# A change to a kernel

A Trainium2 kernel in Tile for eight cores. Each change is traced through the code before it is run; then its result is given, and at the end why.

## The inputs

From the reference program:

~~~python
kernel_name = 'mk_decoder_preln_d1_seqx_r2_2489bd'
~~~

The reference program's inputs, by name, type and shape, before any split over the cores:

~~~text
x: bfloat16 [8, 100, 512]
ctx_1024: bfloat16 [8, 722, 512]
L0_attn_Wi: bfloat16 [512, 512]
L0_attn_bi: bfloat16 [512]
L0_attn_Wg: bfloat16 [512, 512]
L0_attn_bg: bfloat16 [512]
L0_attn_Wo: bfloat16 [512, 512]
L0_attn_bo: bfloat16 [512]
L0_xattn_gamma_media: bfloat16 [512]
L0_xattn_beta_media: bfloat16 [512]
L0_xattn_gamma_lat: bfloat16 [512]
L0_xattn_beta_lat: bfloat16 [512]
L0_xattn_Wq: bfloat16 [512, 1024]
L0_xattn_bq: bfloat16 [1024]
L0_xattn_Wkv: bfloat16 [512, 2048]
L0_xattn_bkv: bfloat16 [2048]
L0_xattn_Wo: bfloat16 [1024, 512]
L0_xattn_bo: bfloat16 [512]
L0_ffn_Wr: bfloat16 [512, 8]
L0_ffn_br: bfloat16 [8]
L0_ffn_W1: bfloat16 [8, 512, 2048]
L0_ffn_W2: bfloat16 [8, 2048, 512]
~~~

## The kernel

This version passes the check below. Parts that the changes do not touch are left out, as marked.

~~~python
import numpy as np
import concourse.bass as bass
import concourse.tile as tile
from concourse.libnrt import PhysicalAddress, get_dma_mask_from_physical
from concourse.replica_groups import logical_to_physical_core_id
from concourse import mybir
BF = mybir.dt.bfloat16
F32 = mybir.dt.float32
U32 = mybir.dt.uint32
A = mybir.AluOpType
AF = mybir.ActivationFunctionType
X = mybir.AxisListType.X
ALL = ("core_a", "core_b", "hbm")
EPS = 1e-5
T, D, M, H, DH, FF, E = 100, 512, 722, 8, 128, 2048, 8
CAP = 128
def input_shard_spec():
    return {
        "x": (ALL, None, None),
        "ctx_1024": (ALL, None, None),
        "L0_ffn_W1": (("core_b", "hbm"), None, None),
        "L0_ffn_W2": (("core_b", "hbm"), None, None),
    }
def kernel(tc, ins, outs):
# ... lines 25 to 50 left out
    ):
        cnt = [0]
        def big(tag):
            cnt[0] += 1
            return psb.tile([128, 512], F32, name=f"{tag}{cnt[0]}", tag=tag)
        def mm():
            cnt[0] += 1
            return psm.tile([128, 512], F32, name=f"mm{cnt[0]}", tag="mm")
        def mmb():
            cnt[0] += 1
            return psm.tile([128, 1024], BF, name=f"mb{cnt[0]}", tag="mm")
        def W(shape, name, dt=BF):
            return wp.tile(shape, dt, name=name)
        def S(shape, name, dt=F32):
            return sp.tile(shape, dt, name=name)
        early_cm = tc.sbuf_pool(name="early", bufs=1)
        ep = early_cm.__enter__()
        def EW(shape, name, dt=BF):
            return ep.tile(shape, dt, name=name)
        man_cm = tc.manual_schedule(engines={mybir.EngineType.PE, mybir.EngineType.DVE, mybir.EngineType.Activation, mybir.EngineType.SP, mybir.EngineType.Pool})
        man_cm.__enter__()
        def load(dst, src):
            nc.sync.dma_start(out=dst, in_=src)
        def row(n):
            return ins[n][:].unsqueeze(0)
        def cols(n, d0, sz):
            return ins[n][d0:d0 + sz * 128].rearrange("(c p) -> c p", p=128)
# ... lines 78 to 102 left out
        def small(dst, src):
            nc.gpsimd.dma_start(out=dst, in_=src)
# ... lines 105 to 130 left out
        idb = cbt[:, 0:128]
        tri = cbt[:, 128:256]
        iota1 = cbt[:, 256:512]
        idf = cft[:, 0:128]
        iota8 = cft[:, 128:136]
        colid = cft[:, 136:152]
        def more_small():
            small(rows[0:1, 1024:1536], row("L0_attn_bo"))
            small(prow_b[0:4, :], cols("L0_xattn_gamma_lat", 0, 4))
            small(prow_b[4:8, :], cols("L0_xattn_beta_lat", 0, 4))
            small(prow_b[8:16, :], cols("L0_xattn_bq", 0, 8))
            small(prow_b[16:24, :], cols("L0_xattn_bkv", 1024, 8))
            small(rows[0:1, 1536:2048], row("L0_xattn_bo"))
# ... lines 144 to 149 left out
        V = W([128, 7, H, 129], "V")
        onesd = W([128, 128], "onesd", F32)
        sende = S([T, 16], "sende", U32)
        def memsets():
            nc.gpsimd.memset(cT[:, :, M:768], 0.0)
            nc.gpsimd.memset(lnT[:, :, T:128], 0.0)
            nc.gpsimd.memset(V[:, :, :, 128:129], 1.0)
            nc.gpsimd.memset(onesd[:], -1.0 / D)
        nc.scalar.preload_act_table(AF.Exp)
        def warm(n):
            pw = mm()
            for _ in range(n):
                nc.tensor.matmul(pw[:], lhsT=ones[:], rhs=wz[:], start=True, stop=True)
        def ln_stats(src, name, k1=1.0, k2=EPS):
            st = S([T, 6], name + "_st")
            mv = S([T, 2], name + "_mv")
            r = S([T, 1], name + "_r")
            nc.vector.bn_stats(st[:], src)
            nc.vector.bn_aggr(mv[:], st[:])
            ve = S([T, 1], name + "_ve")
            nc.vector.tensor_scalar(ve[:], mv[:, 1:2], k1, k2, A.mult, A.add)
            nc.gpsimd.tensor_tensor(r[:], ve[:], nhalf[:T, 0:1], A.pow)
            return mv, r
        def normalize(dst, src, mv, r):
            nc.vector.tensor_scalar(dst, src, mv[:, 0:1], r[:], A.subtract, A.mult)
# ... lines 175 to 179 left out
        def media_bn(j):
            nc.vector.bn_stats(cst[:nrow[j], j, :], ctx_sb[:nrow[j], j, :])
        def media_aggr(j):
            nc.vector.bn_aggr(cmv[:nrow[j], j, :], cst[:nrow[j], j, :])
        def media_rstd(j0, j1):
            nc.vector.tensor_scalar(cve[:, j0:j1].unsqueeze(2), cmv[:, j0:j1, 1:2], EPS, None, A.add)
            nc.gpsimd.tensor_tensor(cr[:, j0:j1], cve[:, j0:j1], nhalf[:, j0:j1], A.pow)
        def media_norm(j0, j1):
            for j in range(j0, j1):
                rr = nrow[j]
                nc.vector.tensor_scalar(cn[:rr, j, :], ctx_sb[:rr, j, :], cmv[:rr, j, 0:1], cr[:rr, j:j + 1], A.subtract, A.mult)
        def media_T(j0, j1):
# ... lines 192 to 194 left out
            pts = [psb.tile([128, 1024], BF, name=f"mt{cnt[0]}{t}", tag=t) for t in ("sa", "sb")]
# ... lines 196 to 200 left out
            def evac():
                for c in range(4):
                    v = pts[c // 2][:, c % 2 * w:c % 2 * w + c1 - c0]
                    if c < 2:
                        nc.vector.tensor_scalar(cT[:, c, c0:c1], v, gm[:, c:c + 1], bm[:, c:c + 1], A.mult, A.add)
                    else:
                        nc.scalar.activation(cT[:, c, c0:c1], v, AF.Identity, bias=bm[:, c:c + 1], scale=gm[:, c:c + 1])
            return evac
        def transpose_act(src):
            pt = mmb()
            for c in range(4):
                nc.tensor.transpose(pt[:, c * T:(c + 1) * T], src[:, c * 128:(c + 1) * 128], idb[:T, :T])
            return pt
        def vblock(j, n):
            rr = nrow[j]
            p = mm()
            for dc in range(4):
                lh = cT[:, dc, j * 128:j * 128 + rr] if j < 6 else lnT[:, dc, 0:T]
                nc.tensor.matmul(p[:rr, :], lhsT=lh, rhs=wv[:, dc, n * 512:(n + 1) * 512], start=(dc == 0), stop=(dc == 3))
            nc.scalar.copy(V[:rr, j, n * 4:n * 4 + 4, 0:128], p[:rr, :].rearrange("p (h d) -> p h d", h=4))
        xnT = S([128, 4, T], "xnT", BF)
        def proj(wt, bias_off):
            p = mm()
            for c in range(4):
                for dc in range(4):
                    nc.tensor.matmul(p[:, c * T:(c + 1) * T], lhsT=wt[:, dc, c * 128:(c + 1) * 128], rhs=xnT[:, dc, :], start=(dc == 0), stop=False)
                nc.tensor.matmul(p[:, c * T:(c + 1) * T], lhsT=rows[:, bias_off + c * 128:bias_off + (c + 1) * 128], rhs=ones[:, 0:T], start=False, stop=True)
            return p
# ... lines 229 to 285 left out
        for c in range(4):
            nc.tensor.matmul(po1[:T, :], lhsT=hT[:, c, :], rhs=woT[:, c, :], start=(c == 0), stop=False)
        nc.tensor.matmul(po1[:T, :], lhsT=ones[:, 0:T], rhs=bo2, start=False, stop=True)
        x1 = S([T, D], "x1")
        nc.vector.scalar_tensor_tensor(x1[:], po1[:T, :], -0.5, x_sb[:], A.mult, A.add)
# ... lines 291 to 293 left out
        pb_ = mmb()
        nc.tensor.transpose(pb_[:, 0:24], prow_b[:], idb[:24, :24])
        vblock(5, 0)
        pcol_b = W([128, 24], "pcol_b", F32)
# ... lines 298 to 305 left out
        for c in range(4):
            nc.tensor.transpose(ptl[c // 2][:, c % 2 * T:(c % 2 + 1) * T], ln[:, c * 128:(c + 1) * 128], idb[:T, :T])
        for c in range(4):
            src = ptl[c // 2][:, c % 2 * T:(c % 2 + 1) * T]
            if c < 2:
                nc.vector.tensor_scalar(lnT[:, c, 0:T], src, gl[:, c:c + 1], bl[:, c:c + 1], A.mult, A.add)
            else:
                nc.scalar.activation(lnT[:, c, 0:T], src, AF.Identity, bias=bl[:, c:c + 1], scale=gl[:, c:c + 1])
        vblock(4, 1)
        qT = S([128, H, T], "qT", BF)
        def qhalf(hh):
            p = mm()
            for k in range(4):
                h = hh * 4 + k
                for dc in range(4):
                    nc.tensor.matmul(p[:, k * T:(k + 1) * T], lhsT=wq[:, dc, h * 128:(h + 1) * 128], rhs=lnT[:, dc, 0:T], start=(dc == 0), stop=(dc == 3))
            nc.vector.scalar_tensor_tensor(qT[:, hh * 4:hh * 4 + 4, :], p[:, 0:400].rearrange("p (k t) -> p k t", k=4), DH ** -0.5, bqs[:, hh * 4:hh * 4 + 4].unsqueeze(2).to_broadcast([128, 4, T]), A.mult, A.add)
        us = {}
        def u_head(h):
            p = mm()
            for dc in range(4):
                nc.tensor.matmul(p[:, dc * T:(dc + 1) * T], lhsT=wkT[:, h, dc * 128:(dc + 1) * 128], rhs=qT[:, h, :], start=True, stop=True)
            u = rp.tile([128, 4, T], BF, name=f"u{h}", tag="u", bufs=3)
            nc.vector.tensor_copy(u[:], p[:, 0:400].rearrange("p (c t) -> p c t", c=4))
            us[h] = u
        Ps = {}
        def sim_head(h):
            ps = [big("sa"), big("sb")]
            P = rp.tile([128, 7, T], BF, name=f"P{h}", tag="P", bufs=3)
            for g, (c0, c1) in enumerate(((0, 4), (4, 7))):
                for c in range(c0, c1):
                    for dc in range(4):
                        lh = cT[:, dc, c * 128:(c + 1) * 128] if c < 6 else lnT[:, dc, :]
                        nc.tensor.matmul(ps[g][:, (c - c0) * T:(c - c0 + 1) * T], lhsT=lh, rhs=us[h][:, dc, :], start=(dc == 0), stop=(dc == 3))
                v = ps[g][:, 0:(c1 - c0) * T]
                nc.vector.tensor_scalar(v, v, 60.0, -60.0, A.min, A.max)
                nc.scalar.activation(P[:, c0:c1, :].rearrange("p c t -> p (c t)"), v, AF.Exp)
            Ps[h] = P
# ... lines 344 to 347 left out
        def av_head(h):
# ... lines 349 to 355 left out
            if k == 1:
# ... lines 357 to 360 left out
                ob = rp.tile([T, 2, 128], BF, name=f"ob{hp}", tag="ob", bufs=2)
                nc.vector.tensor_tensor(ob[:], pvv[:, :, 0:128], rz.to_broadcast([T, 2, 128]), A.mult)
                obs[hp] = ob
        def attention_flag():
            okz = S([T, H], "okz")
            nc.gpsimd.tensor_scalar(okz[:], rzt[:], 1e-26, None, A.is_ge)
            okw = S([T, H], "okw")
            nc.gpsimd.tensor_scalar(okw[:], rzt[:], 1e16, None, A.is_le)
            nc.gpsimd.tensor_tensor(okz[:], okz[:], okw[:], A.mult)
            nc.gpsimd.tensor_scalar(sende[:, 8:16], okz[:], -1.0, 1.0, A.mult, A.add)
        def ot_pair(hp):
            pt = mmb()
            for k in range(2):
                nc.tensor.transpose(pt[:, k * T:(k + 1) * T], obs[hp][:, k, :], idb[:T, :T])
            nc.vector.tensor_tensor(oT[:, hp * 2:hp * 2 + 2, :], pt[:, 0:200].rearrange("p (k t) -> p k t", k=2), bv[:, hp * 2:hp * 2 + 2].unsqueeze(2).to_broadcast([128, 2, T]), A.add)
        qhalf(0)
        vblock(5, 1)
# ... lines 378 to 383 left out
        x1p = [S([T, D], "x1hi", BF), S([T, D], "x1lo", BF)]
        nc.gpsimd.tensor_copy(x1p[0][:], x1[:])
        nc.gpsimd.tensor_tensor(x1p[1][:], x1[:], x1p[0][:], A.subtract)
        wrf = W([128, 4, E], "wrf", F32)
        nc.gpsimd.tensor_copy(wrf[:], wr_b[:])
        brf = W([128, E], "brf", F32)
        nc.gpsimd.tensor_copy(brf[:], br_b[:])
        wrc = W([128, 4, E], "wrc", F32)
        XS = [slice(0, 128), slice(128, 256), slice(256, 512)]
        allx = [W([T, 8, XS[n].stop - XS[n].start], f"allx{n}") for n in range(3)]
        def allx_chunk(c, b):
            n, o = min(c, 2), (128 if c == 3 else 0)
            return allx[n][:, bass.ds(half * 4 + b, 1), o:o + 128].rearrange("p o d -> p (o d)")
        alle = W([T, 8, 16], "alle", U32)
        cc_cm = tc.collective(replica_groups=[list(range(8))], shared_outs=[a[:] for a in allx] + [alle[:]], sems=4)
        cc = cc_cm.__enter__()
        for h in range(1, 8):
            if h + 1 < 8:
                u_head(h + 1)
            sim_head(h)
            av_head(h - 1)
            if h >= 4 and h % 2 == 0:
                ot_pair(h // 2 - 2)
            if h == 3:
                pidv = nc.vector.partition_id()
            if h == 5:
                pm_ = mm()
                for c in range(4):
                    nc.tensor.matmul(pm_[:, 0:E], lhsT=onesd[:], rhs=wrf[:, c, :], start=(c == 0), stop=(c == 3))
                nc.vector.tensor_tensor(wrc[:], wrf[:], pm_[:, 0:E].unsqueeze(1).to_broadcast([128, 4, E]), A.add)
        px2 = [mm(), mm()]
        C2 = [slice(0, 256), slice(256, 512)]
        def out_proj(n, hs, last=False):
            for h in hs:
                nc.tensor.matmul(px2[n][:T, 0:256], lhsT=oT[:, h, :], rhs=wxo[:, h, C2[n]], start=False, stop=last and h == H - 1)
        for n in range(2):
            nc.tensor.matmul(px2[n][:T, 0:256], lhsT=ones[:, 0:T], rhs=rows[:, 1536 + n * 256:1792 + n * 256], start=True, stop=False)
        for n in range(2):
            for part in x1p:
                nc.tensor.matmul(px2[n][:T, 0:256], lhsT=idb[:T, :T], rhs=part[:, C2[n]], start=False, stop=False)
        ot_pair(2)
        av_head(7)
# ... lines 426 to 429 left out
        for n in range(2):
            out_proj(n, range(6, 8), True)
        x2 = S([T, D], "x2")
        st2 = S([T, 2, 6], "st2")
        nc.scalar.copy(x2[:, C2[0]], px2[0][:T, 0:256])
        nc.vector.tensor_copy(x2[:, C2[1]], px2[1][:T, 0:256])
        for n in range(2):
# ... lines 437 to 441 left out
        r = S([T, 1], "ln2_r")
        nc.gpsimd.tensor_tensor(r[:], ve[:], nhalf[:T, 0:1], A.pow)
        warm(1)
        ptf = [mm(), mm()]
        for c in range(4):
            nc.tensor.transpose(ptf[c // 2][:, c % 2 * T:(c % 2 + 1) * T], x2[:, c * 128:(c + 1) * 128], idf[:T, :T])
        x3T = S([128, 4, T], "x3T")
        for n in range(2):
            nc.scalar.copy(x3T[:, n * 2:n * 2 + 2, :], ptf[n][:, 0:2 * T].rearrange("p (c t) -> p c t", c=2))
        send = [S([T, XS[n].stop - XS[n].start], f"send{n}", BF) for n in range(3)]
        nmr = S([T, 1], "nmr")
        nc.gpsimd.tensor_scalar(nmr[:], mv[:, 0:1], r[:], -1.0, A.mult, A.mult)
        for n in range(3):
            nc.scalar.activation(send[n][:], x2[:, XS[n]], AF.Identity, bias=nmr[:], scale=r[:])
        inc = [None] * 4
        pr = mm()
        for c in range(4):
            nc.tensor.matmul(pr[:T, 0:E], lhsT=x3T[:, c, :], rhs=wrc[:, c, :], start=(c == 0), stop=(c == 3))
        zc = S([T, E], "zc")
        nc.vector.scalar_tensor_tensor(zc[:], pr[:T, 0:E], r[:], brf[:T], A.mult, A.add)
        nc.vector.tensor_scalar(zc[:], zc[:], 16.6355, None, A.min)
        mx = S([T, 8], "mx")
        nc.vector.max(mx[:], zc[:])
        nc.vector.max_index(sende[:, 0:8], mx[:], zc[:])
        inc[3] = cc.remote_dma_broadcast_einops(alle[:], sende[:], remote_sem=cc.sems[3], repeat="R p f -> S p R f")
        for n in range(3):
            inc[n] = cc.remote_dma_broadcast_einops(allx[n][:], send[n][:], remote_sem=cc.sems[n], repeat="R p f -> S p R f")
        prob = S([T, 1], "prob")
        nc.scalar.activation(prob[:], mx[:, 0:1], AF.Tanh, scale=0.5)
        nc.scalar.preload_act_table(AF.Gelu)
        warm(8)
        cc.wait_inc(cc.sems[3], inc[3], acquire=[alle[:]])
        for n in range(3):
            cc.wait_inc(cc.sems[n], inc[n], acquire=[allx[n][:]])
        cc_cm.__exit__(None, None, None)
        early_cm.__exit__(None, None, None)
        late_cm = tc.sbuf_pool(name="late", bufs=1, reuse_waits="tile")
        lp = late_cm.__enter__()
        def L(shape, name, dt=F32):
            return lp.tile(shape, dt, name=name)
        mo = S([T, 2, 4], "mo", BF)
        al4 = alle[:, bass.ds(pidv // 4 * 4, 4), 0:1].rearrange("p b o -> p o b")
        nc.vector.tensor_tensor(mo[:], al4.to_broadcast([T, 2, 4]), owt[:T, 0:2].unsqueeze(2).to_broadcast([T, 2, 4]), A.is_equal)
        pn = mm()
        for b in range(4):
            nc.tensor.matmul(pn[:, 0:2], lhsT=ones[:T, :], rhs=mo[:, :, b], start=(b == 0), stop=(b == 3))
        pc = mm()
        pcv = pc[:T, 0:8].rearrange("p (k b) -> p k b", k=2)
        nc.tensor.matmul(pcv, lhsT=tri[:T, :T], rhs=mo[:], start=True, stop=False, skip_group_check=True)
        for b in range(3):
            nc.tensor.matmul(pcv[:, :, b + 1:4], lhsT=ones[:T, 0:T], rhs=mo[:, :, b:b + 1].to_broadcast([T, 2, 3 - b]), start=False, stop=(b == 2), skip_group_check=True)
        nk = S([128, 2], "nk", mybir.dt.int32)
        nc.vector.tensor_scalar(nk[:], pn[:, 0:2], 1.0, float(CAP), A.max, A.min)
        key = S([T, 2, 4], "key")
        nc.vector.scalar_tensor_tensor(key[:], pcv, 1.0, mo[:], A.add, A.mult)
        hh_ = L([128, 2, 16, CAP], "hh", BF)
        yT = L([128, 8, CAP], "yT", BF)
        nc.gpsimd.memset(yT[:], 0.0)
        here = L([32, 2], "here", BF)
        nc.gpsimd.memset(here[:], 0.0)
        here_all = L([32, 8, 2], "here_all", BF)
        fall0 = L([T, 8, 256], "fall0", BF)
        fall1 = L([T, 8, 256], "fall1", BF)
        nc.gpsimd.memset(fall0[:], 0.0)
        nc.gpsimd.memset(fall1[:], 0.0)
        Pm = L([T, 4, 2, CAP], "Pm", BF)
        for b in range(4):
            for k in range(2):
                nc.vector.tensor_scalar(Pm[:, b, k, :], iota1[:T, 0:CAP], key[:, k, b:b + 1], None, A.is_equal)
        eid = S([T, 1], "eid")
        nc.vector.tensor_copy(eid[:], sende[:, 0:1])
        nc.vector.tensor_scalar(prob[:], prob[:], 0.5, 0.5, A.mult, A.add)
        me = S([T, E], "me", BF)
        nc.vector.tensor_scalar(me[:], iota8[:T], eid[:], None, A.is_equal)
        pwl = mm()
        for _ in range(3):
            nc.tensor.matmul(pwl[:, 0:512], lhsT=ones[:], rhs=w1[:, 0, 0, 0:512], start=True, stop=True)
        pe_n = [nc.tensor.shape_register(k) for k in range(2)]
        act_n = [nc.scalar.shape_register(k) for k in range(2)]
        act_y = [nc.scalar.shape_register(2 + k) for k in range(2)]
        for k in range(2):
            n_act = nc.values_load(nk[0:1, k:k + 1], engines=[mybir.EngineType.Activation], min_val=1, max_val=CAP, skip_runtime_bounds_check_because="the vector engine clamps the count")
            nc.scalar.move_shape([act_n[k]], [[(1, n_act), (CAP, 4)]])
            nc.scalar.move_shape([act_y[k]], [[(1, n_act)]])
        xg = L([128, 4, 2 * CAP], "xg", BF)
        def pe_count(k):
            n_pe = nc.values_load(nk[0:1, k:k + 1], engines=[mybir.EngineType.PE], min_val=1, max_val=CAP, skip_runtime_bounds_check_because="the vector engine clamps the count")
            nc.tensor.move_shape([pe_n[k]], [[(1, n_pe)]])
        pe_count(0)
        pxg = [[mm()], [mm()], [mm()], [big("sa"), big("sb")]]
        for c, b in [(c, b) for b in range(4) for c in (0, 1)] + [(c, b) for c in (2, 3) for b in range(4)]:
            for k, p in enumerate(pxg[c]):
                kv = slice(0, 2) if len(pxg[c]) == 1 else slice(k, k + 1)
                nc.tensor.matmul(p[:, 0:256 // len(pxg[c])], lhsT=allx_chunk(c, b), rhs=Pm[:, b, kv, :], start=(b == 0), stop=(b == 3))
        nc.vector.tensor_copy(xg[:, 0, :], pxg[0][0][:, 0:256])
        nc.scalar.copy(xg[:, 1, :], pxg[1][0][:, 0:256])
        nc.vector.tensor_copy(xg[:, 2, :], pxg[2][0][:, 0:256])
        nc.scalar.copy(xg[:, 3, 0:CAP], pxg[3][0][:, 0:CAP])
        nc.vector.tensor_copy(xg[:, 3, CAP:], pxg[3][1][:, 0:CAP])
        rt = S([T, 8], "rt")
        nc.vector.tensor_copy(rt[:], alle[:, :, 0:1].rearrange("p b o -> p (b o)"))
        bad = S([T, 8, 8], "bad", BF)
        nc.vector.tensor_copy(bad[:], alle[:, :, 8:16])
        mall = S([T, E, 8], "mall", BF)
        nc.vector.tensor_tensor(mall[:], rt[:].unsqueeze(1).to_broadcast([T, E, 8]), iota8[:T].unsqueeze(2).to_broadcast([T, E, 8]), A.is_equal)
        msel = S([T, E, 8], "msel")
        nc.vector.tensor_tensor(msel[:], mall[:], owt[:T, 10:18].unsqueeze(1).to_broadcast([T, E, 8]), A.mult)
        mred = S([T, E], "mred")
        nc.vector.tensor_reduce(mred[:], msel[:], X, A.add)
        mredb = S([T, E], "mredb", BF)
        nc.vector.tensor_copy(mredb[:], mred[:])
        def ffn1(k, whole):
            for f4 in range(4):
                p = mm()
                for i, dc in [(i, dc) for dc in range(4) for i in range(4)] if k == f4 == 0 else [(i, dc) for i in range(4) for dc in range(4)]:
                    f = f4 * 4 + i
                    o = p[:, i * CAP:(i + 1) * CAP]
                    v = xg[:, dc, k * CAP:(k + 1) * CAP]
                    if not whole:
                        o, v = o.shape_from_register(pe_n[k]), v.shape_from_register(pe_n[k])
                    nc.tensor.matmul(o, lhsT=w1[:, k, dc, f * 128:(f + 1) * 128], rhs=v, start=(dc == 0 and (i == 0 or not k == f4 == 0)), stop=(dc == 3), skip_group_check=(k == f4 == 0))
                o = hh_[:, k, f4 * 4:f4 * 4 + 4, :]
                v = p[:].rearrange("p (k s) -> p k s", k=4)
                if not whole:
                    o, v = o.shape_from_register(act_n[k]), v.shape_from_register(act_n[k])
                nc.scalar.activation(o, v, AF.Gelu)
        ffn1(0, False)
        pe_count(1)
        pf = big("sa")
        nc.tensor.matmul(pf[:, 0:64], lhsT=ones[:T, :], rhs=mall[:].rearrange("p e b -> p (e b)"), start=True, stop=True)
        nc.tensor.matmul(pf[:, 64:128], lhsT=ones[:T, :], rhs=bad[:], start=True, stop=True)
        nload = S([128, 16], "nload")
        nc.vector.tensor_reduce(nload[:], pf[:, 0:64].rearrange("p (g b) -> p g b", b=4), X, A.add)
        nmax = S([128, 2], "nmax")
        nc.vector.tensor_reduce(nmax[:, 0:1], nload[:], X, A.max)
        nc.vector.tensor_reduce(nmax[:, 1:2], pf[:, 64:128], X, A.max)
        nc.vector.tensor_scalar(nmax[:, 0:1], nmax[:, 0:1], CAP + 0.5, None, A.is_gt)
        flagi = S([128, 1], "flagi", mybir.dt.int32)
        nc.vector.tensor_scalar(flagi[:], nmax[:, 1:2], 0.5, nmax[:, 0:1], A.is_gt, A.max)
        pa = big("sb")
        nc.tensor.matmul(pa[:T, 0:E], lhsT=tri[:T, :T], rhs=me[:], start=True, stop=False)
        nc.tensor.matmul(pa[:T, 0:E], lhsT=ones[:T, 0:T], rhs=mredb[:], start=False, stop=True)
        mslot = S([T, E], "mslot")
        nc.vector.tensor_tensor(mslot[:], pa[:T, 0:E], me[:], A.mult)
        slot = S([T, 1], "slot")
        nc.vector.tensor_reduce(slot[:], mslot[:], X, A.add)
        kk = S([T, 1], "kk")
        ok = S([T, 1], "ok")
        nc.vector.tensor_scalar(ok[:], slot[:], float(CAP), None, A.is_lt)
        nc.vector.scalar_tensor_tensor(kk[:], eid[:], float(CAP), slot[:], A.mult, A.add)
        nc.vector.scalar_tensor_tensor(kk[:], kk[:], 1.0, ok[:], A.add, A.mult)
        nc.vector.tensor_scalar(kk[:], kk[:], 1.0, None, A.subtract)
        ffn1(1, False)
        ALLR = [list(range(8))]
        UNITS = [(c, k) for c in range(4) for k in range(2)]
        C4 = [slice(c * 128, (c + 1) * 128) for c in range(4)]
        y_sb = {u: L([128, 128], f"y{u[0]}{u[1]}", BF) for u in UNITS}
        ally = {u: L([128, 4, 128], f"ally{u[0]}{u[1]}", BF) for u in UNITS}
        FC = [slice(0, 256), slice(256, 384), slice(384, 512)]
        fin = [L([T, FC[n].stop - FC[n].start], f"fin{n}", BF) for n in range(3)]
        fall = [fall0[:], fall1[:, :, 0:128], fall1[:, :, 128:256]]
        def phys(arm, rank):
            return logical_to_physical_core_id(arm.logical - arm.logical % 8 + rank, arm.node_id_4)
        def address(arm, rank):
            return PhysicalAddress.from_phys(phys(arm, rank), node_id=arm.node_id_4)
        def engines(arm, rank):
            mask = get_dma_mask_from_physical(int(arm) % 128, phys(arm, rank))
            return [e for e in range(16) if mask >> e & 1]
        with tc.collective(replica_groups=ALLR, shared_outs=[ally[u][:] for u in UNITS] + [fall0[:], fall1[:], here_all[:]], sems=9) as cc:
            told = cc.remote_dma_broadcast_einops(here_all[:], here[:], remote_sem=cc.sems[8], repeat="R p f -> S p R f")
            cc.wait_inc(cc.sems[8], told, acquire=[here_all[:]])
            def sem_of(u):
                return cc.sems[u[0] + u[1] if u[0] == 3 else u[0]]
            def second(u):
                c, k = u
                i = UNITS.index(u)
                p = mm()
                o = p[:, 0:CAP].shape_from_register(pe_n[k])
                for f in range(16):
                    nc.tensor.matmul(o, lhsT=w2[:, k, f, C4[c]], rhs=hh_[:, k, f, :].shape_from_register(pe_n[k]), start=(f == 0), stop=(f == 15))
                nc.scalar.activation(yT[:, i, :].shape_from_register(act_y[k]), p[:, 0:CAP].shape_from_register(act_y[k]), AF.Copy)
            def send_back(u):
                i = UNITS.index(u)
                cnt[0] += 1
                pt = psb.tile([128, 1024], BF, name=f"yt{cnt[0]}", tag=("sa", "sb")[i % 2])
                nc.tensor.transpose(pt[:, 0:128], yT[:, i, :], idb)
                nc.vector.tensor_copy(y_sb[u][:], pt[:, 0:128])
            def send_all():
                for arm in tc.SwitchCoreId([mybir.EngineType.Pool]):
                    me_ = arm.logical % 8
                    ranks = range(me_ // 4 * 4, me_ // 4 * 4 + 4)
                    free = set(range(16))
                    masks = []
                    for r_ in ranks:
                        mine = [e for e in engines(arm, r_) if e in free][:4]
                        assert len(mine) == 4
                        free -= set(mine)
                        masks.append(sum(1 << e for e in mine))
                    for u in UNITS:
                        moves = []
                        for r_, mask in zip(ranks, masks):
                            pa_ = address(arm, r_)
                            moves.append(bass.RemoteDMATransfer(dma_engine_mask=mask, src=bass.Src(y_sb[u][:]), dst=bass.Dst(ally[u][:, me_ % 4, :], rid=pa_.rid, pnc=pa_.pnc, write_sem=sem_of(u).sem)))
                        cc.remote_dma_fused(moves)
                    pa_ = address(arm, 0)
                    for n in range(3):
                        cc.remote_dma(fall[n][:, arm.logical % 8, :], fin[n][:], remote_sem=cc.sems[5 + n], pid=pa_.pnc, routing_id=pa_.rid, dma_engine_mask=sum(1 << e for e in engines(arm, 0)))
                    if arm.logical % 8 == 0:
                        at = {phys(arm, r_): r_ for r_ in range(8)}
                        total = sum(get_dma_mask_from_physical(p_, int(arm) % 128).bit_count() for p_ in at)
                        for n in range(3):
                            cc.wait_inc(cc.sems[5 + n], total, acquire=[fall[n]])
            pz = [None] * 3
            def combine(c):
                n, o = max(0, c - 1), (128 if c == 1 else 0)
                if o == 0:
                    pz[n] = mm()
                if c < 3:
                    cc.wait_inc(cc.sems[c], 32, acquire=[ally[c, 0][:], ally[c, 1][:]])
                for k in range(2):
                    if c == 3:
                        cc.wait_inc(cc.sems[3 + k], 16, acquire=[ally[c, k][:]])
                    for e2 in range(4):
                        nc.tensor.matmul(pz[n][:T, o:o + 128], lhsT=U[:, e2 * 2 + k, :], rhs=ally[c, k][:, e2, :], start=(k == 0 and e2 == 0), stop=(k == 1 and e2 == 3))
            def finish(n):
                w = FC[n].stop - FC[n].start
                nc.vector.scalar_tensor_tensor(fin[n][:], pz[n][:T, 0:w], prob[:], x2[:, FC[n]], A.mult, A.add)
            def store(n):
                if n == 0:
                    nc.sync.dma_start(out=outs[0][:, :, 0:256].rearrange("r p f -> p r f"), in_=fall0[:])
                else:
                    nc.sync.dma_start(out=outs[0][:, :, 256:512].rearrange("r p f -> p r f"), in_=fall1[:])
            for ui, u in enumerate(UNITS):
                second(u)
                if ui == 1:
                    pk = big("sb")
                    nc.tensor.matmul(pk[:, 0:T], lhsT=kk[:].to_broadcast([T, 128]), rhs=idf[:T, :T], start=True, stop=True)
                    kr = S([128, T], "kr")
                    nc.vector.tensor_copy(kr[:], pk[:, 0:T])
                    U = L([128, E, T], "U", BF)
                if ui >= 1:
                    send_back(UNITS[ui - 1])
                    if ui < 5:
                        for i in range(2 * ui - 2, 2 * ui):
                            nc.vector.tensor_scalar(U[:, i, :], kr[:], colid[:, i:i + 1], None, A.is_equal)
            combine(0)
            send_back(UNITS[7])
# ... lines 689 to 693 left out
            store(1)
        flag = nc.values_load(flagi[0:1, 0:1], min_val=0, max_val=1)
        with tc.If(flag > 0), tc.sbuf_pool(name="gen", bufs=1) as gp:
            def G(shape, name, dt=F32):
                return gp.tile(shape, dt, name=name)
            ghere = G([32, 8, 2], "ghere", BF)
            nc.gpsimd.tensor_copy(ghere[:], here_all[:])
            gmx = G([T, 3], "gmx")
            gmn = G([T, 1], "gmn")
            gP = G([T, 896], "gP", BF)
            for h in range(H):
# ... lines 705 to 707 left out
                for g, src, s0, s1, p0, b0 in pieces:
                    for dc in range(4):
                        nc.tensor.matmul(ps[g][:T, b0:b0 + s1 - s0], lhsT=us[h][:, dc, :], rhs=src[:, dc, s0:s1], start=(dc == 0), stop=(dc == 3))
                for i, (g, src, s0, s1, p0, b0) in enumerate(pieces):
                    nc.vector.tensor_reduce(gmx[:, i:i + 1], ps[g][:T, b0:b0 + s1 - s0], X, A.max)
                nc.vector.tensor_reduce(gmn[:], gmx[:], X, A.max)
# ... lines 714 to 717 left out
                for c in range(7):
                    nc.tensor.transpose(pt[:nrow[c], c * T:(c + 1) * T], gP[:, c * 128:c * 128 + nrow[c]], idb[:T, :T])
                P = rp.tile([128, 7, T], BF, name=f"gP{h}", tag="P", bufs=3)
                for c in range(7):
# ... lines 722 to 726 left out
            px = mm()
            nc.tensor.matmul(px[:T, :], lhsT=ones[:, 0:T], rhs=rows[:, 1536:2048], start=True, stop=False)
            nc.tensor.matmul(px[:T, :], lhsT=idf[:T, :T], rhs=x1[:], start=False, stop=False)
            for h in range(H):
                nc.tensor.matmul(px[:T, :], lhsT=oT[:, h, :], rhs=wxo[:, h, :], start=False, stop=(h == H - 1))
            nc.scalar.copy(x2[:], px[:T, :])
            gmv, gr = ln_stats(x2[:], "gln")
            gsend = G([T, D], "gsend", BF)
            normalize(gsend[:], x2[:], gmv, gr)
            ptf = mm()
            for c in range(4):
                nc.tensor.transpose(ptf[:, c * T:(c + 1) * T], x2[:, c * 128:(c + 1) * 128], idf[:T, :T])
            nc.scalar.copy(x3T[:], ptf[:, 0:400].rearrange("p (c t) -> p c t", c=4))
            pr = mm()
            for c in range(4):
                nc.tensor.matmul(pr[:T, 0:E], lhsT=x3T[:, c, :], rhs=wrc[:, c, :], start=(c == 0), stop=(c == 3))
            nc.vector.scalar_tensor_tensor(zc[:], pr[:T, 0:E], gr[:], brf[:T], A.mult, A.add)
            nc.vector.tensor_scalar(zc[:], zc[:], 16.6355, None, A.min)
            nc.vector.max(mx[:], zc[:])
            nc.vector.max_index(sende[:, 0:8], mx[:], zc[:])
            nc.vector.tensor_copy(eid[:], sende[:, 0:1])
            nc.scalar.activation(prob[:], mx[:, 0:1], AF.Tanh, scale=0.5)
            nc.vector.tensor_scalar(prob[:], prob[:], 0.5, 0.5, A.mult, A.add)
            nc.vector.tensor_scalar(me[:], iota8[:T], eid[:], None, A.is_equal)
            with tc.collective(replica_groups=ALLR, shared_outs=[a[:] for a in allx] + [alle[:]], sems=1) as cg:
                n_in = 0
                for n in range(3):
                    n_in += cg.remote_dma_broadcast_einops(allx[n][:], gsend[:, XS[n]], remote_sem=cg.sems[0], repeat="R p f -> S p R f")
                n_in += cg.remote_dma_broadcast_einops(alle[:], sende[:], remote_sem=cg.sems[0], repeat="R p f -> S p R f")
                cg.wait_inc(cg.sems[0], n_in, acquire=[a[:] for a in allx] + [alle[:]])
            al4 = alle[:, bass.ds(pidv // 4 * 4, 4), 0:1].rearrange("p b o -> p o b")
            nc.vector.tensor_tensor(mo[:], al4.to_broadcast([T, 2, 4]), owt[:T, 0:2].unsqueeze(2).to_broadcast([T, 2, 4]), A.is_equal)
            pc = mm()
            pcv = pc[:T, 0:8].rearrange("p (k b) -> p k b", k=2)
            nc.tensor.matmul(pcv, lhsT=tri[:T, :T], rhs=mo[:], start=True, stop=False, skip_group_check=True)
            for b in range(3):
                nc.tensor.matmul(pcv[:, :, b + 1:4], lhsT=ones[:T, 0:T], rhs=mo[:, :, b:b + 1].to_broadcast([T, 2, 3 - b]), start=False, stop=(b == 2), skip_group_check=True)
            gpos = G([T, 2, 4], "gpos")
            nc.vector.tensor_copy(gpos[:], pcv)
            nc.vector.tensor_copy(rt[:], alle[:, :, 0:1].rearrange("p b o -> p (b o)"))
            nc.vector.tensor_tensor(mall[:], rt[:].unsqueeze(1).to_broadcast([T, E, 8]), iota8[:T].unsqueeze(2).to_broadcast([T, E, 8]), A.is_equal)
            nc.vector.tensor_tensor(msel[:], mall[:], owt[:T, 10:18].unsqueeze(1).to_broadcast([T, E, 8]), A.mult)
            nc.vector.tensor_reduce(mred[:], msel[:], X, A.add)
            nc.vector.tensor_copy(mredb[:], mred[:])
            pa = mm()
            nc.tensor.matmul(pa[:T, 0:E], lhsT=tri[:T, :T], rhs=me[:], start=True, stop=False)
            nc.tensor.matmul(pa[:T, 0:E], lhsT=ones[:T, 0:T], rhs=mredb[:], start=False, stop=True)
            nc.vector.tensor_tensor(mslot[:], pa[:T, 0:E], me[:], A.mult)
            nc.vector.tensor_reduce(slot[:], mslot[:], X, A.add)
            gacc = G([T, D], "gacc")
            nc.vector.memset(gacc[:], 0.0)
            gok = G([T, 1], "gok")
            gsl = G([T, 1], "gsl")
            gy = [G([128, D], f"gy{k}", BF) for k in range(2)]
            gally = G([128, 8, D], "gally", BF)
            for rnd in range(4):
                base = float(rnd * CAP)
                nc.vector.tensor_scalar(key[:], gpos[:], 1.0 - base, None, A.add)
                nc.vector.tensor_tensor(key[:], key[:], mo[:], A.mult)
                for b in range(4):
                    for k in range(2):
                        nc.vector.tensor_scalar(Pm[:, b, k, :], iota1[:T, 0:CAP], key[:, k, b:b + 1], None, A.is_equal)
                for c in range(4):
                    p = mm()
                    for b in range(4):
                        nc.tensor.matmul(p[:, 0:256], lhsT=allx_chunk(c, b), rhs=Pm[:, b, :, :], start=(b == 0), stop=(b == 3))
                    nc.vector.tensor_copy(xg[:, c, :], p[:, 0:256])
                for k in range(2):
                    ffn1(k, True)
                    p = mm()
                    for f in range(16):
                        nc.tensor.matmul(p[:], lhsT=hh_[:, k, f, :], rhs=w2[:, k, f, :], start=(f == 0), stop=(f == 15))
                    nc.vector.tensor_copy(gy[k][:], p[:])
                nc.vector.tensor_scalar(gsl[:], slot[:], -base, None, A.add)
                nc.vector.tensor_scalar(ok[:], gsl[:], float(CAP), None, A.is_lt)
                nc.vector.tensor_scalar(gok[:], gsl[:], 0.0, None, A.is_ge)
                nc.vector.tensor_tensor(ok[:], ok[:], gok[:], A.mult)
                nc.vector.scalar_tensor_tensor(kk[:], eid[:], float(CAP), gsl[:], A.mult, A.add)
                nc.vector.scalar_tensor_tensor(kk[:], kk[:], 1.0, ok[:], A.add, A.mult)
                nc.vector.tensor_scalar(kk[:], kk[:], 1.0, None, A.subtract)
                pk = mm()
                nc.tensor.matmul(pk[:, 0:T], lhsT=kk[:].to_broadcast([T, 128]), rhs=idf[:T, :T], start=True, stop=True)
                nc.vector.tensor_copy(kr[:], pk[:, 0:T])
                for i in range(E):
                    nc.vector.tensor_scalar(U[:, i, :], kr[:], colid[:, i:i + 1], None, A.is_equal)
                for k in range(2):
                    with tc.collective(replica_groups=ALLR, shared_outs=[gally[:]], sems=1) as cg:
                        n_in = cg.remote_dma_broadcast_einops(gally[:], gy[k][:], remote_sem=cg.sems[0], repeat="R p f -> S p R f")
                        cg.wait_inc(cg.sems[0], n_in, acquire=[gally[:]])
                    p = mm()
                    for e2 in range(4):
                        nc.tensor.matmul(p[:T, :], lhsT=U[:, e2 * 2 + k, :], rhs=gally[:, bass.ds(half * 4 + e2, 1), :].rearrange("p o d -> p (o d)"), start=(e2 == 0), stop=(e2 == 3))
                    nc.vector.tensor_tensor(gacc[:], gacc[:], p[:T, :], A.add)
            gfin = G([T, D], "gfin", BF)
            nc.vector.scalar_tensor_tensor(gfin[:], gacc[:], prob[:], x2[:], A.mult, A.add)
            with tc.collective(replica_groups=ALLR, shared_outs=[a[:] for a in allx], sems=1) as cg:
                n_in = 0
                for n in range(3):
                    n_in += cg.remote_dma_broadcast_einops(allx[n][:], gfin[:, XS[n]], remote_sem=cg.sems[0], repeat="R p f -> S p R f")
                cg.wait_inc(cg.sems[0], n_in, acquire=[a[:] for a in allx])
            for n in range(3):
                nc.sync.dma_start(out=outs[0][:, :, XS[n]].rearrange("r p f -> p r f"), in_=allx[n][:])
        late_cm.__exit__(None, None, None)
        man_cm.__exit__(None, None, None)
~~~

## The check

Each version is built for the chip and then run in the instruction-level simulator with its race detector on. The run must end, and the outputs must be finite and agree with the reference within bounds. A version can fail by a data race, a semaphore race, a deadlock, NaN or inf, wrong values, a read of memory that it has not written, or a refusal by the build. The simulator fills memory that was never written with NaN and refuses most reads of bytes that still belong to an earlier tile. Tile gives a tile its slot at its first write; tiles of one tag take their slots in the order in which the code first writes them, while other ready work may be reordered; a deadlock over slots is found when the kernel is built. The race detector takes semaphore waits and drains, with what follows from them, as order. Queue order serves between TensorE's matmuls and transposes, except in the row-tile case below; on another engine it does not order a compute instruction's write after an earlier compute instruction's read, whatever the distance. It also counts as data races, when nothing orders them, two engines on one PSUM bank and 32-partition quadrant, reads included; two matmuls from different row tiles of one tiling mode into one bank and quadrant; and two Pool instructions in which different Q7 cores both read or both write the same 16 partitions, the cores being counted from each operand's start partition. A wait on an engine's compute instruction covers its earlier compute instructions. Most reads of SBUF or PSUM bytes last written under another tensor's name are refused, padding included.

## Change 1, to the kernel above

~~~diff
--- before.py
+++ after.py
@@ -390,12 +390,14 @@
         nc.gpsimd.tensor_copy(brf[:], br_b[:])
         wrc = W([128, 4, E], "wrc", F32)
         XS = [slice(0, 128), slice(128, 256), slice(256, 512)]
-        allx = [W([T, 8, XS[n].stop - XS[n].start], f"allx{n}") for n in range(3)]
+        allx = [W([128, 8, XS[n].stop - XS[n].start], f"allx{n}") for n in range(3)]
+        for n in range(3):
+            nc.gpsimd.memset(allx[n][96:128], 0.0)
         def allx_chunk(c, b):
             n, o = min(c, 2), (128 if c == 3 else 0)
             return allx[n][:, bass.ds(half * 4 + b, 1), o:o + 128].rearrange("p o d -> p (o d)")
         alle = W([T, 8, 16], "alle", U32)
-        cc_cm = tc.collective(replica_groups=[list(range(8))], shared_outs=[a[:] for a in allx] + [alle[:]], sems=4)
+        cc_cm = tc.collective(replica_groups=[list(range(8))], shared_outs=[a[:T] for a in allx] + [alle[:]], sems=4)
         cc = cc_cm.__enter__()
         for h in range(1, 8):
             if h + 1 < 8:
@@ -465,14 +467,14 @@
         nc.vector.max_index(sende[:, 0:8], mx[:], zc[:])
         inc[3] = cc.remote_dma_broadcast_einops(alle[:], sende[:], remote_sem=cc.sems[3], repeat="R p f -> S p R f")
         for n in range(3):
-            inc[n] = cc.remote_dma_broadcast_einops(allx[n][:], send[n][:], remote_sem=cc.sems[n], repeat="R p f -> S p R f")
+            inc[n] = cc.remote_dma_broadcast_einops(allx[n][:T], send[n][:], remote_sem=cc.sems[n], repeat="R p f -> S p R f")
         prob = S([T, 1], "prob")
         nc.scalar.activation(prob[:], mx[:, 0:1], AF.Tanh, scale=0.5)
         nc.scalar.preload_act_table(AF.Gelu)
         warm(8)
         cc.wait_inc(cc.sems[3], inc[3], acquire=[alle[:]])
         for n in range(3):
-            cc.wait_inc(cc.sems[n], inc[n], acquire=[allx[n][:]])
+            cc.wait_inc(cc.sems[n], inc[n], acquire=[allx[n][:T]])
         cc_cm.__exit__(None, None, None)
         early_cm.__exit__(None, None, None)
         late_cm = tc.sbuf_pool(name="late", bufs=1, reuse_waits="tile")
@@ -496,6 +498,8 @@
         nc.vector.scalar_tensor_tensor(key[:], pcv, 1.0, mo[:], A.add, A.mult)
         hh_ = L([128, 2, 16, CAP], "hh", BF)
         yT = L([128, 8, CAP], "yT", BF)
+        Pm = L([128, 4, 2, CAP], "Pm", BF)
+        nc.gpsimd.memset(Pm[96:128], 0.0)
         nc.gpsimd.memset(yT[:], 0.0)
         here = L([32, 2], "here", BF)
         nc.gpsimd.memset(here[:], 0.0)
@@ -504,10 +508,9 @@
         fall1 = L([T, 8, 256], "fall1", BF)
         nc.gpsimd.memset(fall0[:], 0.0)
         nc.gpsimd.memset(fall1[:], 0.0)
-        Pm = L([T, 4, 2, CAP], "Pm", BF)
         for b in range(4):
             for k in range(2):
-                nc.vector.tensor_scalar(Pm[:, b, k, :], iota1[:T, 0:CAP], key[:, k, b:b + 1], None, A.is_equal)
+                nc.vector.tensor_scalar(Pm[:T, b, k, :], iota1[:T, 0:CAP], key[:, k, b:b + 1], None, A.is_equal)
         eid = S([T, 1], "eid")
         nc.vector.tensor_copy(eid[:], sende[:, 0:1])
         nc.vector.tensor_scalar(prob[:], prob[:], 0.5, 0.5, A.mult, A.add)
@@ -528,11 +531,13 @@
             n_pe = nc.values_load(nk[0:1, k:k + 1], engines=[mybir.EngineType.PE], min_val=1, max_val=CAP, skip_runtime_bounds_check_because="the vector engine clamps the count")
             nc.tensor.move_shape([pe_n[k]], [[(1, n_pe)]])
         pe_count(0)
+        pe_count(1)
         pxg = [[mm()], [mm()], [mm()], [big("sa"), big("sb")]]
         for c, b in [(c, b) for b in range(4) for c in (0, 1)] + [(c, b) for c in (2, 3) for b in range(4)]:
-            for k, p in enumerate(pxg[c]):
-                kv = slice(0, 2) if len(pxg[c]) == 1 else slice(k, k + 1)
-                nc.tensor.matmul(p[:, 0:256 // len(pxg[c])], lhsT=allx_chunk(c, b), rhs=Pm[:, b, kv, :], start=(b == 0), stop=(b == 3))
+            for k in range(2):
+                one = len(pxg[c]) == 1
+                o = pxg[c][0][:, k * CAP:(k + 1) * CAP] if one else pxg[c][k][:, 0:CAP]
+                nc.tensor.matmul(o.shape_from_register(pe_n[k]), lhsT=allx_chunk(c, b), rhs=Pm[:, b, k, :].shape_from_register(pe_n[k]), start=(b == 0 and (k == 0 or not one)), stop=(b == 3), skip_group_check=True)
         nc.vector.tensor_copy(xg[:, 0, :], pxg[0][0][:, 0:256])
         nc.scalar.copy(xg[:, 1, :], pxg[1][0][:, 0:256])
         nc.vector.tensor_copy(xg[:, 2, :], pxg[2][0][:, 0:256])
@@ -566,7 +571,6 @@
                     o, v = o.shape_from_register(act_n[k]), v.shape_from_register(act_n[k])
                 nc.scalar.activation(o, v, AF.Gelu)
         ffn1(0, False)
-        pe_count(1)
         pf = big("sa")
         nc.tensor.matmul(pf[:, 0:64], lhsT=ones[:T, :], rhs=mall[:].rearrange("p e b -> p (e b)"), start=True, stop=True)
         nc.tensor.matmul(pf[:, 64:128], lhsT=ones[:T, :], rhs=bad[:], start=True, stop=True)
@@ -588,9 +592,11 @@
         kk = S([T, 1], "kk")
         ok = S([T, 1], "ok")
         nc.vector.tensor_scalar(ok[:], slot[:], float(CAP), None, A.is_lt)
-        nc.vector.scalar_tensor_tensor(kk[:], eid[:], float(CAP), slot[:], A.mult, A.add)
-        nc.vector.scalar_tensor_tensor(kk[:], kk[:], 1.0, ok[:], A.add, A.mult)
-        nc.vector.tensor_scalar(kk[:], kk[:], 1.0, None, A.subtract)
+        kh = S([T, 1], "kh", BF)
+        kl = S([T, 1], "kl", BF)
+        nc.vector.scalar_tensor_tensor(kh[:], eid[:], float(CAP), ok[:], A.mult, A.mult)
+        nc.vector.scalar_tensor_tensor(kk[:], slot[:], 1.0, ok[:], A.add, A.mult)
+        nc.vector.tensor_scalar(kl[:], kk[:], 1.0, None, A.subtract)
         ffn1(1, False)
         ALLR = [list(range(8))]
         UNITS = [(c, k) for c in range(4) for k in range(2)]
@@ -675,7 +681,8 @@
                 second(u)
                 if ui == 1:
                     pk = big("sb")
-                    nc.tensor.matmul(pk[:, 0:T], lhsT=kk[:].to_broadcast([T, 128]), rhs=idf[:T, :T], start=True, stop=True)
+                    for part in (kh, kl):
+                        nc.tensor.matmul(pk[:, 0:T], lhsT=part[:].to_broadcast([T, 128]), rhs=idb[:T, :T], start=(part is kh), stop=(part is kl))
                     kr = S([128, T], "kr")
                     nc.vector.tensor_copy(kr[:], pk[:, 0:T])
                     U = L([128, E, T], "U", BF)
@@ -748,12 +755,12 @@
             nc.scalar.activation(prob[:], mx[:, 0:1], AF.Tanh, scale=0.5)
             nc.vector.tensor_scalar(prob[:], prob[:], 0.5, 0.5, A.mult, A.add)
             nc.vector.tensor_scalar(me[:], iota8[:T], eid[:], None, A.is_equal)
-            with tc.collective(replica_groups=ALLR, shared_outs=[a[:] for a in allx] + [alle[:]], sems=1) as cg:
+            with tc.collective(replica_groups=ALLR, shared_outs=[a[:T] for a in allx] + [alle[:]], sems=1) as cg:
                 n_in = 0
                 for n in range(3):
-                    n_in += cg.remote_dma_broadcast_einops(allx[n][:], gsend[:, XS[n]], remote_sem=cg.sems[0], repeat="R p f -> S p R f")
+                    n_in += cg.remote_dma_broadcast_einops(allx[n][:T], gsend[:, XS[n]], remote_sem=cg.sems[0], repeat="R p f -> S p R f")
                 n_in += cg.remote_dma_broadcast_einops(alle[:], sende[:], remote_sem=cg.sems[0], repeat="R p f -> S p R f")
-                cg.wait_inc(cg.sems[0], n_in, acquire=[a[:] for a in allx] + [alle[:]])
+                cg.wait_inc(cg.sems[0], n_in, acquire=[a[:T] for a in allx] + [alle[:]])
             al4 = alle[:, bass.ds(pidv // 4 * 4, 4), 0:1].rearrange("p b o -> p o b")
             nc.vector.tensor_tensor(mo[:], al4.to_broadcast([T, 2, 4]), owt[:T, 0:2].unsqueeze(2).to_broadcast([T, 2, 4]), A.is_equal)
             pc = mm()
@@ -785,7 +792,7 @@
                 nc.vector.tensor_tensor(key[:], key[:], mo[:], A.mult)
                 for b in range(4):
                     for k in range(2):
-                        nc.vector.tensor_scalar(Pm[:, b, k, :], iota1[:T, 0:CAP], key[:, k, b:b + 1], None, A.is_equal)
+                        nc.vector.tensor_scalar(Pm[:T, b, k, :], iota1[:T, 0:CAP], key[:, k, b:b + 1], None, A.is_equal)
                 for c in range(4):
                     p = mm()
                     for b in range(4):
@@ -819,12 +826,12 @@
                     nc.vector.tensor_tensor(gacc[:], gacc[:], p[:T, :], A.add)
             gfin = G([T, D], "gfin", BF)
             nc.vector.scalar_tensor_tensor(gfin[:], gacc[:], prob[:], x2[:], A.mult, A.add)
-            with tc.collective(replica_groups=ALLR, shared_outs=[a[:] for a in allx], sems=1) as cg:
+            with tc.collective(replica_groups=ALLR, shared_outs=[a[:T] for a in allx], sems=1) as cg:
                 n_in = 0
                 for n in range(3):
-                    n_in += cg.remote_dma_broadcast_einops(allx[n][:], gfin[:, XS[n]], remote_sem=cg.sems[0], repeat="R p f -> S p R f")
-                cg.wait_inc(cg.sems[0], n_in, acquire=[a[:] for a in allx])
+                    n_in += cg.remote_dma_broadcast_einops(allx[n][:T], gfin[:, XS[n]], remote_sem=cg.sems[0], repeat="R p f -> S p R f")
+                cg.wait_inc(cg.sems[0], n_in, acquire=[a[:T] for a in allx])
             for n in range(3):
-                nc.sync.dma_start(out=outs[0][:, :, XS[n]].rearrange("r p f -> p r f"), in_=allx[n][:])
+                nc.sync.dma_start(out=outs[0][:, :, XS[n]].rearrange("r p f -> p r f"), in_=allx[n][:T])
         late_cm.__exit__(None, None, None)
         man_cm.__exit__(None, None, None)
~~~

### Trace

1. The diff, hunk by hunk.
 - `allx` grows from T=100 to 128 partitions, Pool memsets cover `allx[n][96:128]`, and shared_outs take `a[:T]`.
 - The first broadcast and its acquire use `allx[n][:T]`.
 - `Pm` is allocated earlier in "late", with 128 partitions, and Pool zeroes `Pm[96:128]`. The DVE writes go to `Pm[:T, ...]`.
 - `pe_count(1)` moves ahead of the gather. The gather matmuls become one per (c, b, k), with outputs and `rhs` shaped by `pe_n[k]`, into the `pxg` banks of tags mm, sa and sb.
 - The old `pe_count(1)` after `ffn1(0, False)` goes.
 - `kk` is split into bf16 `kh` and `kl`, and the `pk` matmul becomes two accumulating ones with `idb`.
 - The general branch takes `[:T]` on `allx` and `Pm`.

2. Does the `allx` memset collide with the peers' writes? It covers rows 96 to 127, and the broadcast writes rows 0 to 99, so rows 96 to 99 are written twice. The memset stands before `cc_cm.__enter__()`, and `a[:T]` in shared_outs names the overlapping rows, so the collective's opening depends on the memset. The wait on `cc.sems[n]` then acquires `allx[n][:T]`. Rows 100 to 127 are written only by the memset, under the name `allx`, before the matmul that reads them. Start partition 96 with 32 rows is a whole quadrant. No uncovered row remains.

3. `Pm` is the same pattern: Pool writes rows 96 to 127, then DVE overwrites 96 to 99 across all b and k. Both accesses are through one tile, so the overlap is a tracked write-after-write. Does a contraction over 128 rows alter the sum? Rows 100 to 127 are zero in both operands, so each adds 0. In the general branch those rows still hold zero, because the round loop writes only `[:T]`. Partition count does not change bytes per partition, so `allx` and `Pm` cost no extra space there.

4. `pe_count(1)` early: `nk` is written by DVE from `pn` before any of this, and the load is on the PE. `pe_n[0]` and `pe_n[1]` are separate registers, and the removed later call carried nothing else. `ffn1(1, False)` and `second` still find `pe_n[1]` set. Closed.

5. Accumulation flags of the gather. For c=0, b=0: k=0 has start True and clears the bank's bits; k=1 has start False, finds its columns clear, and overwrites. At b=1 to 3 both add. For c=3 the two k's sit in sa and sb, and each has `not one` True, so start holds at b=0. c=0 and c=1 interleave in different tiles and hence different banks, so neither start clears the other's bits. This agrees with the per-bank zero region that the Trainium skill states under "PSUM — Partial Sum Buffer". `skip_group_check=True` fits the shared-bank form. The flags are sound.

6. Which columns do those matmuls write? For `one`, o is `pxg[c][0][:, k * CAP:(k + 1) * CAP]` shaped by `pe_n[k]`, whose shape is `[(1, n_pe)]`: n columns starting at k*128. So columns [0, n0) and [128, 128+n1) are written. Before the change, `p[:, 0:256]` was written whole. n is `nk`, the clamp to [1, 128] of the count in `pn`, which sums `mo` over T=100 rows and four blocks: at most 400 tokens for a group of four cores, with two experts per core.

7. How full can n be? Each token's top index selects one expert, and the four cores of a group hold eight experts, as `U[:, e2 * 2 + k, :]` with four e2 shows. For every column to be written, all eight counts would have to reach 128, or 1024 tokens; only 400 exist. An even spread gives about n=50, writing columns 0 to 49 and 128 to 177. At least some cores must therefore have n<128.

8. Who reads the rest? `nc.vector.tensor_copy(xg[:, 0, :], pxg[0][0][:, 0:256])` is an unchanged line and reads all 256 columns, as do the copies of chunks 1 and 2. Chunk 3 reads `pxg[3][0][:, 0:CAP]` and `pxg[3][1][:, 0:CAP]`, 128 columns each. With n=50, columns 50 to 127 and 178 to 255 of `pxg[0][0]` have not been written under that tile. No memset of these PSUM tiles is printed, and `mm()` only names a fresh tile. start clears status bits, not data, and writes nothing in those columns.

9. Could the unwritten columns be tolerated because `ffn1` later reads `xg` only through `shape_from_register(pe_n[k])`? That limits the later use: with whole=False, `v` stops at n, so values would be right. But the refusal is on the copy's own read. Those PSUM slots have been rotated through earlier mm, sa and sb tiles (`pwl`, `pc`, `pn`, the attention tiles), so the tail bytes belong to an earlier tile or were never written. `second` contrasts: its activation reads `p` through `act_y[k]`, and `yT` is memset so that the full transpose is covered. Here neither guard is present. The suspicion is followed to a failure.

10. The kk split. For ok=1: `kh` = eid*128, at most 896, exact in bf16; `kk` = slot+1; `kl` = slot, at most 127, exact. Sum eid*128+slot, as before. For ok=0: `kh`=0, `kk`=0, `kl`=-1, sum -1, matching no `colid` that held before. Both matmuls are bf16 with `idb[:T, :T]`, start on kh and stop on kl, in one bank. `kh` and `kl` are DVE-written before use, and `ok` is written first. The general branch recomputes `kk` itself and uses its own fp32 matmul. Closed.

11. Remaining `[:T]` edits in the general branch match partition counts: `gsend` and `gfin` are T rows, and the output store reads `allx[n][:T]` of T rows. `send_all` is partly left out and is untouched.

12. Ranking: the memset overlaps, flags and kk split hold. The fault is the full-width evacuation of `pxg` after register-shaped writes. It is met at the first `xg` copy on a core whose counts are below 128, on every schedule, before any later consumer. The forecast is a refused read of unwritten or earlier-tile PSUM bytes.

Verdict before the run: it reads memory that it has not written, or goes out of bounds (chance of passing: 5 in 100).

### Result

The version read memory that it had not written, or went out of bounds.

~~~text
concourse.bass_interp.WorkerFailure: Worker process crashed during simulation: 2 (exit code 1), 3 (exit code 1), 4 (exit code 1), 5 (exit code 1), 6 (exit code 1), 7 (exit code 1), 8 (exit code 1)
Worker 2 raised RuntimeError: Attempt to read data for psum tensor mm73_1137 (id: 77) accessed memory that's potentially conflicting with
- mm69_1036 (line 58, id: 73)
(The other workers' errors are in this exception's `raised`, and on stderr.)
~~~

## Trying a fix

Steps 8 and 9 found this. `mm73_1137` is likely `pxg[0][0]`, and `mm69_1036` the `warm(8)` tile four names earlier in its slot. The five full-width copies must stop at the counts; `act_y[k]`, already loaded, supplies that width.

~~~diff
--- before.py
+++ after.py
@@ -539,9 +539,8 @@
                 o = pxg[c][0][:, k * CAP:(k + 1) * CAP] if one else pxg[c][k][:, 0:CAP]
                 nc.tensor.matmul(o.shape_from_register(pe_n[k]), lhsT=allx_chunk(c, b), rhs=Pm[:, b, k, :].shape_from_register(pe_n[k]), start=(b == 0 and (k == 0 or not one)), stop=(b == 3), skip_group_check=True)
-        nc.vector.tensor_copy(xg[:, 0, :], pxg[0][0][:, 0:256])
-        nc.scalar.copy(xg[:, 1, :], pxg[1][0][:, 0:256])
-        nc.vector.tensor_copy(xg[:, 2, :], pxg[2][0][:, 0:256])
-        nc.scalar.copy(xg[:, 3, 0:CAP], pxg[3][0][:, 0:CAP])
-        nc.vector.tensor_copy(xg[:, 3, CAP:], pxg[3][1][:, 0:CAP])
+        for c in range(4):
+            for k in range(2):
+                v = pxg[c][0][:, k * CAP:(k + 1) * CAP] if len(pxg[c]) == 1 else pxg[c][k][:, 0:CAP]
+                nc.scalar.activation(xg[:, c, k * CAP:(k + 1) * CAP].shape_from_register(act_y[k]), v.shape_from_register(act_y[k]), AF.Copy)
         rt = S([T, 8], "rt")
         nc.vector.tensor_copy(rt[:], alle[:, :, 0:1].rearrange("p b o -> p (b o)"))
~~~

Each copy now reads exactly the `nk` columns that the gather wrote, and `ffn1` reads the same columns of `xg`; the general branch fills `xg` whole first. No space is added. The crash may have hidden a race: the Pool memsets that start at partition 96 count their Q7 cores from there, unlike the full-height memsets beside them. That second fault is the main risk. Chance of passing: 55 in 100.

The patched version passed the check.

The run confirms that narrowing all eight copies by `act_y[k]` is enough to pass; it was not run on a chip. The patch cures the fault. It gives up the share of the copies that the vector engine took. The feared race at the partition 96 memsets was not reported. "full-height memsets beside them" fits only `yT`: `here` has 32 partitions, `fall0` and `fall1` have 100. Naming `pxg[0][0]` and `warm(8)` rests on left-out lines, which hold the slot counts and further tile calls that set the numbers.

## Why change 1 failed

The deciding rule is the check's own: most reads of bytes that still belong to an earlier tile are refused, a copy's among them, whatever later reads use. Before the change, each matmul wrote all 256 columns (128 in each tile of chunk 3), so the copies were covered.

On a chip the stale columns would land in the tail of `xg`. `ffn1(k, False)` reads `xg` only through `pe_n[k]`, and the general branch rewrites all of `xg` before `ffn1(k, True)`, so by the code only the checker objects.

The trace in hindsight. The forecast was right, and steps 6 to 9 decided it. The result settles the doubt in step 9 about tolerated columns: the copy's own read is refused.

Step 11 is false in "`send_all` is partly left out": its definition is printed whole, and what is left out there is lines 689 to 693, after `send_back(UNITS[7])`. This does not affect the finding. The patched version keeps the split of `kk`, the memsets and the early `pe_count(1)`, so those closings are consistent with its pass in the simulator.

To carry over. When a matmul's output is narrowed to a runtime count, check that every evacuation of that PSUM tile reads only columns written under that tile: narrow it by the same count, in a register of its own engine, or have the tail written first. This holds in the check even if later consumers already ignore the tail.
